# A change to a kernel

A Trainium2 kernel in raw Bass. Each change is traced through the code before it is run; then its result is given, and at the end why.

## The inputs

From the reference program:

~~~python
kernel_name = 'mk_xattn_seq_d1_seqx_r2_807a65'
~~~

The reference program's inputs, by name, type and shape:

~~~text
x: float32 [4, 2048, 512]
ctx_1024: float32 [4, 77, 512]
mask_1x1xSxS2_if1: int32 [1, 1, 2048, 77]
L0_xattn_Wq: float32 [512, 512]
L0_xattn_bq: float32 [512]
L0_xattn_Wk: float32 [512, 512]
L0_xattn_bk: float32 [512]
L0_xattn_Wv: float32 [512, 512]
L0_xattn_bv: float32 [512]
L0_xattn_Wo: float32 [512, 512]
L0_xattn_bo: float32 [512]
L0_xattn_ln_g: float32 [512]
L0_xattn_ln_b: float32 [512]
~~~

## The kernel

This version passes the check below. Parts that the changes do not touch are left out, as marked.

~~~python
from contextlib import ExitStack
import numpy as np
import concourse.bass as bass
from concourse import mybir
FP32 = mybir.dt.float32
FP32R = mybir.dt.float32r
BF16 = mybir.dt.bfloat16
I32 = mybir.dt.int32
ALU = mybir.AluOpType
ACT = mybir.ActivationFunctionType
AX = mybir.AxisListType
def xattn_program(nc, x, ctx, mask, Wq, bq, Wk, bk, Wv, bv, Wo, bo, ln_g, ln_b, out):
    B, S, D = x.shape
    SK = ctx.shape[1]
    H = 16
    DK = D // H
    P = 128
    C = D // P
    HG = H // C
    GK = HG * SK
    T = 4
    ROWS = T * P
    NB = B * S // ROWS
    NT = NB * T
    BB = S // ROWS
    MT = S // P
    HA = 4
    HV = H - HA
    RING = 3
    SCALE = float(np.sqrt(np.float32(DK)))
    NEG = -1e9 * SCALE
    LN_EPS = 1e-5
    SUM_EPS = 1e-9
    STEPS = NB + 3
    LOOP_FROM, LOOP_TO = 3, 3 + (NB - 3) // BB * BB
    x_rows = x.rearrange("b s d -> (b s) d").rearrange("(n p) d -> n p d", p=P)
    out_rows = out.rearrange("b s d -> (b s) d").rearrange("(n p) d -> n p d", p=P)
    es = ExitStack()
    with es:
        def sb(name, shape, dt):
            return es.enter_context(nc.sbuf_tensor(name, shape, dt))
        def sem(name):
            return es.enter_context(nc.semaphore(name))
        ident = sb("ident", [P, P], FP32)
        minus_half = sb("minus_half", [P, 1], FP32)
        ln_eps = sb("ln_eps", [P, 1], FP32)
        WqT_hi = sb("WqT_hi", [P, C, D], FP32R)
        WqT_lo = sb("WqT_lo", [P, C, D], FP32R)
        WoT_hi = sb("WoT_hi", [P, C, D], FP32R)
        WoT_lo = sb("WoT_lo", [P, C, D], FP32R)
        K_hi = sb("K_hi", [P, C, B, SK], FP32R)
        K_lo = sb("K_lo", [P, C, B, SK], FP32R)
        Kd_hi = sb("Kd_hi", [P, C, HG, SK], FP32R)
        Kd_lo = sb("Kd_lo", [P, C, HG, SK], FP32R)
        V_all = sb("V_all", [SK, B, D], FP32)
        V_now = sb("V_now", [SK, D], FP32)
        mask_f = sb("mask_f", [P, MT, SK], FP32)
        mask_bias = sb("mask_bias", [P, MT, SK], BF16)
        qk_bias = sb("qk_bias", [P, 2 * C], FP32)
        bo_row = sb("bo_row", [P, D], FP32)
        g_row = sb("g_row", [P, D], FP32)
        b_row = sb("b_row", [P, D], FP32)
        with nc.sbuf_tensor("WvT_lo", [P, RING, C, D], FP32R) as under_x_bo, \
                nc.sbuf_tensor("WvT_hi", [P, C, D], FP32R) as under_Y:
            WvT_lo, WvT_hi = under_x_bo[:, RING - 1, :, :], under_Y[:, :, :]
        x_bo = sb("x_bo", [P, RING, T, D], FP32)
        Y = sb("Y", [P, T, D], FP32)
        x_in = sb("x_in", [P, T, D], FP32)
        xT_hi = AT_hi = sb("xT_AT_hi", [P, C, ROWS], FP32R)
        xT_lo = AT_lo = sb("xT_AT_lo", [P, C, ROWS], FP32R)
        QT_hi = sb("QT_hi", [P, 2, C, ROWS], FP32R)
        QT_lo = sb("QT_lo", [P, 2, C, ROWS], FP32R)
        E = sb("E", [P, T, H, SK], FP32)
        PT = sb("PT", [P, H, ROWS], FP32)
        rowmax = sb("rowmax", [P, T, H], FP32)
        exp_bias = sb("exp_bias", [P, T, HA], FP32)
        rowsum = sb("rowsum", [P, T, H], FP32)
        rowsum_eps = sb("rowsum_eps", [P, T, H], FP32)
        inv_sum = sb("inv_sum", [P, T, H], FP32)
        bn = sb("bn", [P, T, 6], FP32)
        mean_var = sb("mean_var", [P, T, 2], FP32)
        var_eps = sb("var_eps", [P, T], FP32)
        rstd = sb("rstd", [P, T], FP32)
        W_nat = {n: PT[:, C * i:C * i + C, :] for i, n in enumerate("kvqo")}
        flat = E[:, :, :, :].rearrange("p t h k -> p (t h k)")
        ctx_nat = flat[0:SK, 0:B * D].rearrange("p (b d) -> p b d", b=B)
        qk_nat = flat[0:2 * C, B * D:B * D + P]
        bv_row = V_now[:, :]
        VT = PT[:, 0:C, 0:B * SK]
        ctxT_hi, ctxT_lo = (w[:, :, :].rearrange("p c d -> p (c d)")[:, 0:C * B * SK]
                            .rearrange("p (c n) -> p c n", c=C) for w in (WoT_hi, WoT_lo))
        W_hi = {"q": WqT_hi, "o": WoT_hi, "k": QT_hi[:, 1, :, :],
                "v": WvT_hi}
        W_lo = {"q": WqT_lo, "o": WoT_lo, "k": QT_lo[:, 1, :, :],
                "v": WvT_lo}
        mask_i = Y[:, :, :].rearrange("p t d -> p (t d)")[:, 0:MT * SK].bitcast(I32) \
            .rearrange("p (t k) -> p t k", t=MT)
        banks = [es.enter_context(nc.psum_tensor(f"bank{i}", [P, 4, 512], FP32)) if i == 0 else
                 es.enter_context(nc.psum_tensor(f"bank{i}", [P, 512], FP32)) for i in (0, 4, 5, 6, 7)]
        scores_ps, pt_ps_bank, *turn_banks = banks
        def prep_bank(n):
            if n >= EARLY:
                k = n - EARLY
                return turn_banks[0][:, :] if k < LATE_IN_TURN and k % 2 else pt_ps_bank[:, :]
            return scores_ps[:, n % 5, :] if n % 5 < 4 else pt_ps_bank[:, :]
        def pt_depth(s):
            return 4 if isinstance(s, int) and s == NB + 1 else 1
        def pt_bank(s, g):
            return scores_ps[:, g, :] if pt_depth(s) == 4 else pt_ps_bank[:, :]
        def out_bank(i):
            return turn_banks[i % 3][:, :]
        def xt_bank(i):
            return turn_banks[(T + i) % 3][:, :]
        def q_bank(g):
            return turn_banks[(2 * T + g) % 3][:, :]
        def av_bank(g):
            return turn_banks[(3 * T + g) % 3]
        w_loaded = {n: [sem(f"w{n}_loaded{i}") for i in range(C)] for n in "kvqo"}
        ctx_loaded = sem("ctx_loaded")
        qk_loaded = sem("qk_loaded")
        bv_loaded = sem("bv_loaded")
        bo_loaded = sem("bo_loaded")
        rows_loaded = sem("rows_loaded")
        mask_loaded = sem("mask_loaded")
        ident_zeroed = sem("ident_zeroed")
        ident_ready = sem("ident_ready")
        Kd_zeroed = sem("Kd_zeroed")
        prep_ps = sem("prep_ps")
        prep_act = sem("prep_act")
        prep_dve = sem("prep_dve")
        mask_ready = sem("mask_ready")
        x_loaded = [sem(f"x_loaded{i}") for i in range(T)]
        xt_ps = sem("xt_ps")
        xt_hi = sem("xt_hi")
        xt_lo = sem("xt_lo")
        x_bo_ready = sem("x_bo_ready")
        q_ps = sem("q_ps")
        q_hi = sem("q_hi")
        q_ready = sem("q_ready")
        kd_ready = sem("kd_ready")
        s_ps = sem("s_ps")
        biased = sem("biased")
        max_ready = sem("max_ready")
        exp_bias_ready = sem("exp_bias_ready")
        shifted = sem("shifted")
        exp_ready = sem("exp_ready")
        weighted = sem("weighted")
        sum_ready = sem("sum_ready")
        sum_eps_ready = sem("sum_eps_ready")
        inv_ready = sem("inv_ready")
        probs_ready = sem("probs_ready")
        pt_ps = sem("pt_ps")
        pt_ready = sem("pt_ready")
        v_ready = sem("v_ready")
        av_ps = sem("av_ps")
        at_hi = sem("at_hi")
        at_lo = sem("at_lo")
        out_ps = sem("out_ps")
        y_ready = sem("y_ready")
        bn_ready = sem("bn_ready")
        aggr_turn = sem("aggr_turn")
        stats_ready = sem("stats_ready")
        centered = sem("centered")
        var_eps_ready = sem("var_eps_ready")
        rstd_ready = sem("rstd_ready")
        scaled = sem("scaled")
        normed = sem("normed")
        finished = sem("finished")
        stored = [sem(f"stored{i}") for i in range(T)]
        block = es.enter_context(nc.Block())
        PREP = ([("bias", None, 0)] + [("wT", "q", i) for i in range(C)] + [("ctxT", None, c) for c in range(C)] +
                [("wT", "k", i) for i in range(C)] + [("K", None, g) for g in range(C)])
        EARLY = len(PREP)
        PREP += ([("wT", "v", i) for i in range(C)] + [("VT", None, g) for g in range(C)] +
                 [("V", None, b) for b in range(B)] +
                 [("wT", "o", i) for i in range(C)])
        LATE_IN_TURN = 2 * C
        FILLS_BEHIND = (2, 0, 0, 3, 4, 4, 4, 0)
        assert sum(FILLS_BEHIND) == EARLY and BB == 4
        def fills_behind(unit):
            at = sum(FILLS_BEHIND[:unit])
            return range(at, at + FILLS_BEHIND[unit])
        def readers(use):
            return {"bias": ("dve",), "V": ("dve",), "VT": ("act",)}.get(use[0], ("act", "dve"))
        def prep_count(engine, n):
            return sum(engine in readers(u) for u in PREP[:n])
        def dve_count(kind, w, c):
            return prep_count("dve", PREP.index((kind, w, c)) + 1)
        def valid(tile):
            return not isinstance(tile, int) or 0 <= tile < NT
        def has(b):
            return not isinstance(b, int) or 0 <= b < NB
        def is_last(s, i):
            return isinstance(s, int) and s == STEPS - 1 and i == T - 1
        def steps(engine, step):
            for s in range(1, LOOP_FROM):
                step(s, s % BB)
            with engine.Fori(0, (LOOP_TO - LOOP_FROM) // BB) as i:
                for k in range(LOOP_FROM, LOOP_FROM + BB):
                    step(BB * i + k, k % BB)
            for s in range(LOOP_TO, STEPS):
                step(s, s % BB)
        @block.sync
        def _(sp):
            def load_w(n, w, i):
                sp.dma_start(W_nat[n][:, i, :], w[i * P:i * P + P, :]).then_inc(w_loaded[n][i], 16)
            def load_x(i):
                sp.dma_start(x_in[:, i, :], x_rows[i]).then_inc(x_loaded[i], 16)
            def load_row(n, row, vector):
                sp.dma_start(row, vector.rearrange("(a n) -> a n", a=1).broadcast_to((row.shape[0], D))) \
                    .then_inc(n, 16)
            load_x(0), load_w("q", Wq, 0), load_x(1), load_x(2), load_x(3)
            for i in range(1, C):
                load_w("q", Wq, i)
            sp.dma_start(ctx_nat, ctx.rearrange("b k d -> k b d")).then_inc(ctx_loaded, 16)
            for i in range(C):
                load_w("k", Wk, i)
            load_row(bo_loaded, bo_row[:, :], bo)
            sp.dma_start(mask_i, mask.rearrange("a b (t p) k -> p (a b t) k", p=P)).then_inc(mask_loaded, 16)
            for i in range(C):
                load_w("v", Wv, i)
            load_row(bv_loaded, bv_row, bv)
            for i in range(C):
                load_w("o", Wo, i)
            load_row(rows_loaded, g_row[:, :], ln_g)
            load_row(rows_loaded, b_row[:, :], ln_b)
            def step(s, phase):
                b_out = s - 3
                b_next = s + 1
                def store(i):
                    if has(b_out):
                        if is_last(s, i):
                            sp.wait_ge(finished, 1)
                        else:
                            sp.wait_ge(normed, 4 * b_out + i + 1)
                        sp.dma_start(out_rows[bass.ds(4 * b_out + i, 1)].rearrange("a p d -> p (a d)"),
                                     Y[:, i, :]).then_inc(stored[i], 16)
                def load(i):
                    if has(s) and has(b_next):
                        sp.wait_ge(xt_ps, 4 * s + i + 1)
                        sp.wait_ge(x_bo_ready, 4 * s + i + 1)
                        sp.dma_start(x_in[:, i, :],
                                     x_rows[bass.ds(4 * b_next + i, 1)].rearrange("a p d -> p (a d)")) \
                            .then_inc(x_loaded[i], 16)
                load(0), load(1), load(2), store(0), store(1), load(3), store(2), store(3)
            step(0, 0)
            steps(sp, step)
            for i in range(T):
                sp.wait_ge(stored[i], 16 + 16 * NB)
        @block.tensor
        def _(pe):
            mm = nc.tensor.matmul
            def accumulate(bank, products):
                for n, (a, b) in enumerate(products):
                    last = mm(bank, a, b, start=(n == 0), stop=(n == len(products) - 1))
                return last
            def fill(n):
                kind, w, c = PREP[n]
                bank = prep_bank(n)
                k = n - EARLY
                if k < 0:
                    before = n - 5
                elif k < LATE_IN_TURN:
                    before = n - 2 if k >= 2 else EARLY - 1
                else:
                    before = n - 2 if k == LATE_IN_TURN else n - 1
                if k == 1:
                    pe.wait_ge(q_ready, 2)
                if before >= 0 and PREP[before][0] == "VT":
                    pe.wait_ge(prep_act, prep_count("act", before + 1))
                elif before >= 0:
                    pe.wait_ge(prep_dve, prep_count("dve", before + 1))
                if kind == "bias":
                    pe.wait_ge(qk_loaded, 32)
                    last = nc.tensor.transpose(bank[:, 0:2 * C], qk_nat, ident[0:2 * C, 0:2 * C])
                elif kind == "wT":
                    pe.wait_ge(w_loaded[w][c], 16)
                    for k in range(C):
                        last = nc.tensor.transpose(bank[:, k * P:k * P + P], W_nat[w][:, c, k * P:k * P + P],
                                                   ident[:, :])
                elif kind == "ctxT":
                    if c == 0:
                        pe.wait_ge(ctx_loaded, 16)
                    for b in range(B):
                        last = nc.tensor.transpose(bank[:, b * SK:b * SK + SK],
                                                   ctx_nat[:, b, c * P:c * P + P], ident[0:SK, 0:SK])
                elif kind == "K":
                    pe.wait_ge(prep_dve, max(dve_count("ctxT", None, C - 1), dve_count("wT", "k", c)))
                    products = [(W_hi["k"][:, k, c * P:c * P + P], ctxT_lo[:, k, :]) for k in range(C)]
                    products += [(W_lo["k"][:, k, c * P:c * P + P], ctxT_hi[:, k, :]) for k in range(C)]
                    products += [(W_hi["k"][:, k, c * P:c * P + P], ctxT_hi[:, k, :]) for k in range(C)]
                    last = accumulate(bank[:, 0:B * SK], products)
                elif kind == "VT":
                    pe.wait_ge(prep_dve, dve_count("wT", "v", c))
                    products = [(W_hi["v"][:, k, c * P:c * P + P], ctxT_lo[:, k, :]) for k in range(C)]
                    products += [(W_lo["v"][:, k, c * P:c * P + P], ctxT_hi[:, k, :]) for k in range(C)]
                    products += [(W_hi["v"][:, k, c * P:c * P + P], ctxT_hi[:, k, :]) for k in range(C)]
                    last = accumulate(bank[:, 0:B * SK], products)
                else:
                    pe.wait_ge(prep_act, prep_count("act", PREP.index(("VT", None, C - 1)) + 1))
                    for g in range(C):
                        last = nc.tensor.transpose(bank[0:SK, g * P:g * P + P], VT[:, g, c * SK:c * SK + SK],
                                                   ident[:, :])
                last.then_inc(prep_ps, 1)
            def step(s, phase):
                bx, bs, ba, bo_ = s, s - 1, s - 2, s - 3
                def XT(i):
                    if not has(bx):
                        return
                    pe.wait_ge(x_loaded[i], 16 * bx + 16)
                    if i < 3 and has(bo_):
                        pe.wait_ge(y_ready, 4 * bo_ + i + 2)
                    elif i < 3 and bx:
                        pe.wait_ge(q_ready, 4 * bx)
                    if isinstance(bx, int) and bx == 1 and i == 2:
                        pe.wait_ge(prep_act, prep_count("act", EARLY + LATE_IN_TURN))
                    if i == 3:
                        pe.wait_ge(xt_lo, 4 * bx + 1)
                    for k in range(C):
                        last = nc.tensor.transpose(xt_bank(i)[:, k * P:k * P + P], x_in[:, i, k * P:k * P + P],
                                                   ident[:, :])
                    last.then_inc(xt_ps, 1)
                def Q(g):
                    if not has(bx):
                        return
                    if g == 0:
                        pe.wait_ge(xt_lo, 4 * bx + 4)
                    if g == 3:
                        pe.wait_ge(q_ready, 4 * bx + 1)
                    if isinstance(bx, int) and bx == 0:
                        pe.wait_ge(prep_dve, dve_count("wT", "q", g))
                    last = accumulate(q_bank(g), [(w[:, k, g * P:g * P + P], r[:, k, :])
                                                  for w, r in ((WqT_lo, xT_hi), (WqT_hi, xT_lo), (WqT_hi, xT_hi))
                                                  for k in range(C)])
                    last.then_inc(q_ps, 1)
                def S(t, half):
                    if not has(bs):
                        return
                    tile = 4 * bs + t
                    if t == 0 and half == 0:
                        pe.wait_ge(q_ready, 4 * bs + 4)
                    if not isinstance(tile, int) or tile:
                        pe.wait_ge(biased, 2 * tile - 1 + half)
                    if t == 0 and phase == 1:
                        pe.wait_ge(kd_ready, 2 * (bs // BB) + half + 1)
                    for g in (2 * half, 2 * half + 1):
                        last = accumulate(scores_ps[:, g, 0:GK],
                                          [(q[:, (phase - 1) % 2, g, t * P:t * P + P],
                                            kd[:, g, :, :].rearrange("p j k -> p (j k)"))
                                           for q, kd in ((QT_lo, Kd_hi), (QT_hi, Kd_lo), (QT_hi, Kd_hi))])
                    last.then_inc(s_ps, 1)
                def PTr(t, g):
                    tile = 4 * bs + t - 3
                    if not valid(tile):
                        return
                    if g == 0:
                        pe.wait_ge(probs_ready, tile + 1)
                        if isinstance(tile, int) and tile == 0:
                            pe.wait_ge(prep_dve, prep_count("dve", len(PREP)))
                    if pt_depth(s) == 1 and (not isinstance(tile, int) or tile or g):
                        pe.wait_ge(pt_ready, 4 * tile + g)
                    elif pt_depth(s) == 4:
                        if t == 0:
                            pe.wait_ge(biased, 2 * NT)
                        else:
                            pe.wait_ge(pt_ready, 4 * tile + g - 3)
                    for j in range(HG):
                        last = nc.tensor.transpose(pt_bank(s, g)[0:SK, j * P:j * P + P],
                                                   E[:, (t + 1) % 4, HG * g + j, :], ident[:, :])
                    last.then_inc(pt_ps, 1)
                def AV(g):
                    if not has(ba):
                        return
                    if g == 0:
                        pe.wait_ge(pt_ready, 16 * ba + 16)
                        if phase == 2:
                            pe.wait_ge(v_ready, ba // BB + 1)
                    if g == 3:
                        pe.wait_ge(at_lo, 4 * ba + 1)
                    elif has(bx):
                        pe.wait_ge(q_ready, 4 * bx + g + 2)
                    elif has(bo_):
                        pe.wait_ge(y_ready, 4 * bo_ + (4, 2, 3)[g])
                    for j in range(HG):
                        h = HG * g + j
                        last = mm(av_bank(g)[DK * j:DK * j + DK, :], V_now[:, DK * h:DK * h + DK],
                                  PT[0:SK, h, :], start=True, stop=True, tile_position=(0, DK * j))
                    last.then_inc(av_ps, 1)
                def OUT(i):
                    if not has(bo_):
                        return
                    if i == 0:
                        pe.wait_ge(at_lo, 4 * bo_ + 4)
                    if i == 3:
                        pe.wait_ge(y_ready, 4 * bo_ + 1)
                    last = accumulate(out_bank(i), [(a[:, k, i * P:i * P + P], w[:, k, :])
                                                    for a, w in ((AT_hi, WoT_lo), (AT_lo, WoT_hi), (AT_hi, WoT_hi))
                                                    for k in range(C)])
                    last.then_inc(out_ps, 1)
                def late(n):
                    fill(EARLY + n)
                if isinstance(s, int) and s == 0:
                    for unit in range(2 * T):
                        XT(unit) if unit < T else Q(unit - T)
                        for n in fills_behind(unit):
                            fill(n)
                    pe.wait_ge(prep_dve, prep_count("dve", EARLY))
                    return
                if isinstance(s, int) and s == 1:
                    late(0), late(1), S(0, 0), late(2), S(0, 1), late(3), XT(0), S(1, 0), late(4), S(1, 1)
                    late(5), late(6), late(7), S(2, 0), late(8), XT(1), XT(2), late(9), XT(3), late(10)
                    S(2, 1), late(11), S(3, 0), late(12), Q(0), late(13), Q(1), late(14), Q(2), late(15), Q(3)
                    PTr(3, 0), S(3, 1), PTr(3, 1), PTr(3, 2), PTr(3, 3)
                    return
                if isinstance(s, int) and s == 2:
                    XT(0), S(0, 0), PTr(0, 0), XT(1), S(0, 1), PTr(0, 1), XT(2), XT(3), PTr(0, 2), S(1, 0)
                    S(1, 1), PTr(0, 3), Q(0), PTr(1, 0), Q(1), PTr(1, 1), S(2, 0), PTr(1, 2), S(2, 1)
                    PTr(1, 3), Q(2), PTr(2, 0), PTr(2, 1), S(3, 0), PTr(2, 2), S(3, 1), PTr(2, 3), Q(3), AV(0)
                    PTr(3, 0), AV(1), PTr(3, 1), AV(2), PTr(3, 2), AV(3), PTr(3, 3)
                    return
                if isinstance(s, int) and s == NB:
                    S(0, 0), PTr(0, 0), S(0, 1), PTr(0, 1), OUT(0), PTr(0, 2), S(1, 0), PTr(0, 3), OUT(1)
                    PTr(1, 0), S(1, 1), PTr(1, 1), OUT(2), PTr(1, 2), S(2, 0), PTr(1, 3), OUT(3), PTr(2, 0)
                    S(2, 1), PTr(2, 1), S(3, 0), PTr(2, 2), S(3, 1), PTr(2, 3), AV(0), PTr(3, 0), AV(1)
                    PTr(3, 1), AV(2), PTr(3, 2), AV(3), PTr(3, 3)
                    return
                if isinstance(s, int) and s == NB + 1:
                    PTr(0, 0), PTr(0, 1), PTr(0, 2), PTr(0, 3), OUT(0), OUT(1), OUT(2), OUT(3), PTr(1, 0)
                    PTr(1, 1), PTr(1, 2), PTr(1, 3), PTr(2, 0), PTr(2, 1), PTr(2, 2), PTr(2, 3), AV(0), AV(1)
                    AV(2), AV(3)
                    return
                if isinstance(s, int) and s == NB + 2:
                    OUT(0), OUT(1), OUT(2), OUT(3)
                    return
                S(0, 0), S(0, 1), PTr(0, 0), OUT(0), PTr(0, 1), S(1, 0), S(1, 1), PTr(0, 2), OUT(1), PTr(0, 3)
                OUT(2), PTr(1, 0), OUT(3), PTr(1, 1), XT(0), XT(1), PTr(1, 2), XT(2), S(2, 0), PTr(1, 3)
                XT(3), S(2, 1), S(3, 0), PTr(2, 0), Q(0), PTr(2, 1), Q(1), PTr(2, 2), Q(2), S(3, 1), PTr(2, 3)
                Q(3), AV(0), PTr(3, 0), AV(1), PTr(3, 1), AV(2), PTr(3, 2), AV(3), PTr(3, 3)
            pe.wait_ge(ident_ready, 1)
            step(0, 0)
            steps(pe, step)
        @block.scalar
        def _(act):
            cp = nc.scalar.activation
            act.dma_start(qk_nat[0:C, :], bq.rearrange("(g p) -> g p", p=P)).then_inc(qk_loaded, 16)
            act.dma_start(qk_nat[C:2 * C, :], bk.rearrange("(g p) -> g p", p=P)).then_inc(qk_loaded, 16)
            act.wait_ge(ident_zeroed, 3)
            cp(rstd[:, 0:1], minus_half[:, :], ACT.Exp)
            def fill_out(n):
                kind, w, c = PREP[n]
                if "act" not in readers(PREP[n]):
                    return
                bank = prep_bank(n)
                act.wait_ge(prep_ps, n + 1)
                if (kind, w, c) == ("wT", "v", 0):
                    act.wait_ge(mask_ready, 2)
                if kind == "K":
                    last = cp(K_hi[:, c, :, :].rearrange("p b k -> p (b k)"), bank[:, 0:B * SK],
                              ACT.Identity, bias=qk_bias[:, C + c:C + c + 1])
                elif kind == "VT":
                    last = cp(VT[:, c, :], bank[:, 0:B * SK], ACT.Copy)
                elif kind == "ctxT":
                    last = cp(ctxT_hi[:, c, :], bank[:, 0:B * SK], ACT.Copy)
                else:
                    last = cp(W_hi[w][:, :, c * P:c * P + P], bank.rearrange("p (k r) -> p k r", k=C), ACT.Copy)
                last.then_inc(prep_act, 1)
            def step(s, phase):
                bx, bs, ba, bo_ = s, s - 1, s - 2, s - 3
                def XT_hi(i):
                    if not has(bx):
                        return
                    act.wait_ge(xt_ps, 4 * bx + i + 1)
                    cp(xT_hi[:, :, i * P:i * P + P], xt_bank(i).rearrange("p (k r) -> p k r", k=C),
                       ACT.Copy).then_inc(xt_hi, 1)
                def Q_hi(g):
                    if not has(bx):
                        return
                    act.wait_ge(q_ps, 4 * bx + g + 1)
                    cp(QT_hi[:, phase % 2, g, :], q_bank(g), ACT.Identity, bias=qk_bias[:, g:g + 1]).then_inc(q_hi, 1)
                def K_copy(half):
                    if phase != 0 or not has(s):
                        return
                    if isinstance(s, int) and s == 0:
                        act.wait_ge(prep_dve, dve_count("K", None, 2 * half + 1))
                    else:
                        act.wait_ge(s_ps, 8 * s - 1 + half)
                    groups = slice(2 * half, 2 * half + 2)
                    for src, dst in ((K_hi, Kd_hi), (K_lo, Kd_lo)):
                        for j in range(HG):
                            rows = slice(DK * j, DK * j + DK)
                            last = cp(dst[rows, groups, j, :],
                                      src[rows, groups, bass.ds(s // BB, 1), :]
                                      .rearrange("p g b k -> p g (b k)").bitcast(FP32), ACT.Copy)
                    last.then_inc(kd_ready, 1)
                def exponent(t):
                    tile = 4 * bs + t - 1
                    if not valid(tile):
                        return
                    act.wait_ge(shifted, tile + 1)
                    act.wait_ge(exp_bias_ready, tile + 1)
                    i = (t + 3) % 4
                    for h in range(HV, H):
                        cp(E[:, i, h, :], E[:, i, h, :], ACT.Exp, scale=1.0 / SCALE,
                           bias=exp_bias[:, i, h - HV:h - HV + 1])
                    e = E[:, i, 0:HV, :]
                    cp(e, e, ACT.Exp, scale=1.0 / SCALE).then_inc(exp_ready, 1)
                def PT_out(t, g):
                    tile = 4 * bs + t - 3
                    if not valid(tile):
                        return
                    act.wait_ge(pt_ps, 4 * tile + g + 1)
                    i = (t + 1) % 4
                    cp(PT[0:SK, HG * g:HG * g + HG, i * P:i * P + P],
                       pt_bank(s, g)[0:SK, :].rearrange("p (j r) -> p j r", j=HG), ACT.Copy).then_inc(pt_ready, 1)
                def V_copy():
                    if phase != 2 or not has(ba):
                        return
                    if isinstance(ba, int) and ba == 0:
                        act.wait_ge(prep_dve, dve_count("V", None, B - 1))
                    else:
                        act.wait_ge(av_ps, 4 * ba)
                    cp(V_now[:, :], V_all[:, bass.ds(ba // BB, 1), :].rearrange("p b d -> p (b d)"),
                       ACT.Copy).then_inc(v_ready, 1)
                def AV_hi(g):
                    if not has(ba):
                        return
                    act.wait_ge(av_ps, 4 * ba + g + 1)
                    cp(AT_hi[:, g, :], av_bank(g)[:, :], ACT.Copy).then_inc(at_hi, 1)
                def LN_scale(i):
                    if not has(bo_):
                        return
                    act.wait_ge(centered, 4 * bo_ + i + 1)
                    act.wait_ge(rstd_ready, 4 * bo_ + i + 1)
                    cp(Y[:, i, :], Y[:, i, :], ACT.Copy, scale=rstd[:, i:i + 1]).then_inc(scaled, 1)
                def late_hi(n):
                    fill_out(EARLY + n)
                if isinstance(s, int) and s == 0:
                    act.wait_ge(Kd_zeroed, 2)
                    for unit in range(2 * T):
                        if unit == T:
                            act.wait_ge(prep_dve, 1)
                        XT_hi(unit) if unit < T else Q_hi(unit - T)
                        for n in fills_behind(unit):
                            fill_out(n)
                            if PREP[n] == ("K", None, 1):
                                K_copy(0)
                            if PREP[n] == ("K", None, 3):
                                K_copy(1)
                    return
                if isinstance(s, int) and s == 1:
                    late_hi(0), late_hi(1), late_hi(2), late_hi(3), XT_hi(0), late_hi(4), late_hi(5)
                    late_hi(6), late_hi(7), exponent(1), XT_hi(1), XT_hi(2), exponent(2), XT_hi(3)
                    late_hi(12), late_hi(13), Q_hi(0), Q_hi(1), late_hi(14), exponent(3), Q_hi(2), late_hi(15)
                    PT_out(3, 0), Q_hi(3), PT_out(3, 1), PT_out(3, 2), PT_out(3, 3)
                    return
                if isinstance(s, int) and s == 2:
                    XT_hi(0), PT_out(0, 0), XT_hi(1), PT_out(0, 1), XT_hi(2), XT_hi(3), PT_out(0, 2)
                    exponent(0), PT_out(0, 3), exponent(1), PT_out(1, 0), PT_out(1, 1), PT_out(1, 2)
                    exponent(2), PT_out(1, 3), Q_hi(0), Q_hi(1), PT_out(2, 0), Q_hi(2), PT_out(2, 1), V_copy()
                    PT_out(2, 2), PT_out(2, 3), exponent(3), Q_hi(3), PT_out(3, 0), AV_hi(0), AV_hi(1)
                    PT_out(3, 1), PT_out(3, 2), AV_hi(2), AV_hi(3), PT_out(3, 3)
                    return
                if isinstance(s, int) and s == NB:
                    PT_out(0, 0), exponent(0), PT_out(0, 1), PT_out(0, 2), PT_out(0, 3), exponent(1)
                    PT_out(1, 0), PT_out(1, 1), PT_out(1, 2), PT_out(1, 3), exponent(2), PT_out(2, 0)
                    PT_out(2, 1), LN_scale(0), PT_out(2, 2), LN_scale(1), PT_out(2, 3), exponent(3)
                    PT_out(3, 0), AV_hi(0), PT_out(3, 1), AV_hi(1), PT_out(3, 2), AV_hi(2), AV_hi(3)
                    PT_out(3, 3), LN_scale(2), LN_scale(3)
                    return
                if isinstance(s, int) and s == NB + 1:
                    PT_out(0, 0), PT_out(0, 1), PT_out(0, 2), exponent(0), PT_out(0, 3), PT_out(1, 0)
                    PT_out(1, 1), PT_out(1, 2), PT_out(1, 3), PT_out(2, 0), PT_out(2, 1), PT_out(2, 2)
                    PT_out(2, 3), LN_scale(0), AV_hi(0), AV_hi(1), LN_scale(1), AV_hi(2), AV_hi(3)
# ... lines 574 to 587 left out
        def _(dve):
            tt = nc.vector.tensor_tensor
            for i in range(T):
                dve.sem_inc(stored[i], 16)
            for kd in (Kd_hi, Kd_lo):
                nc.vector.memset(kd[:, :, :, :].bitcast(FP32), 0.0).then_inc(Kd_zeroed, 1)
            def fill_out(n):
                kind, w, c = PREP[n]
# ... lines 596 to 611 left out
                elif kind == "V":
                    dve.wait_ge(bv_loaded, 16)
                    last = tt(V_all[:, c, :], bank[0:SK, :], bv_row, ALU.add)
                else:
                    dve.wait_ge(prep_act, prep_count("act", n + 1))
                    cols = slice(c * P, c * P + P)
                    last = tt(W_lo[w][:, :, cols], bank.rearrange("p (k r) -> p k r", k=C),
                              W_hi[w][:, :, cols].bitcast(FP32), ALU.subtract)
                last.then_inc(prep_dve, 1)
            def masks():
                dve.wait_ge(mask_loaded, 16)
                nc.vector.tensor_copy(mask_f[:, :, :], mask_i).then_inc(mask_ready, 1)
                dve.wait_ge(mask_ready, 1)
                nc.vector.tensor_scalar(mask_bias[:, :, :], mask_f[:, :, :], 0.0, NEG,
                                        ALU.is_equal, ALU.mult).then_inc(mask_ready, 1)
            def step(s, phase):
                bx, bs, ba, bo_ = s, s - 1, s - 2, s - 3
                def XT_lo(i):
                    if not has(bx):
                        return
                    dve.wait_ge(xt_hi, 4 * bx + i + 1)
                    cols = slice(i * P, i * P + P)
                    tt(xT_lo[:, :, cols], xt_bank(i).rearrange("p (k r) -> p k r", k=C),
                       xT_hi[:, :, cols].bitcast(FP32), ALU.subtract).then_inc(xt_lo, 1)
                def Q_lo(g):
                    if not has(bx):
                        return
                    dve.wait_ge(q_hi, 4 * bx + g + 1)
                    nc.vector.scalar_tensor_tensor(out=QT_lo[:, phase % 2, g, :], in0=q_bank(g),
                                                   scalar=qk_bias[:, g:g + 1],
                                                   in1=QT_hi[:, phase % 2, g, :].bitcast(FP32),
                                                   op0=ALU.add, op1=ALU.subtract).then_inc(q_ready, 1)
                def bias(t, half):
                    tile = 4 * bs + t
                    if not valid(tile):
                        return
                    dve.wait_ge(s_ps, 2 * tile + half + 1)
                    if half == 0 and (not isinstance(tile, int) or tile >= 4):
                        dve.wait_ge(pt_ps, 4 * tile - 12)
                    tt(E[:, t, 2 * HG * half:2 * HG * half + 2 * HG, :].rearrange("p (g j) k -> p g j k", g=2),
                       scores_ps[:, 2 * half:2 * half + 2, 0:GK].rearrange("p g (j k) -> p g j k", j=HG),
                       mask_bias[:, bass.ds(bs % BB * T + t, 1), :].unsqueeze(2).broadcast_to((P, 2, HG, SK)),
                       ALU.add).then_inc(biased, 1)
                def row_max(t):
                    tile = 4 * bs + t
                    if not valid(tile):
                        return
                    dve.wait_ge(biased, 2 * tile + 2)
                    nc.vector.tensor_reduce(out=rowmax[:, t, :], in_=E[:, t, :, :], op=ALU.max, axis=AX.X) \
                        .then_inc(max_ready, 1)
                def shift(t):
                    tile = 4 * bs + t
                    if not valid(tile):
                        return
                    dve.wait_ge(max_ready, tile + 1)
                    nc.vector.tensor_scalar(exp_bias[:, t, :], rowmax[:, t, HV:H], -1.0 / SCALE, None, ALU.mult) \
                        .then_inc(exp_bias_ready, 1)
                    e = E[:, t, 0:HV, :]
                    tt(e, e, rowmax[:, t, 0:HV].unsqueeze(2).broadcast_to((P, HV, SK)), ALU.subtract) \
                        .then_inc(shifted, 1)
                def row_sum(t):
                    tile = 4 * bs + t - 2
                    if not valid(tile):
                        return
                    i = (t + 2) % 4
                    dve.wait_ge(weighted, tile + 1)
                    nc.vector.tensor_reduce(out=rowsum[:, i, :], in_=E[:, i, :, :], op=ALU.add, axis=AX.X) \
                        .then_inc(sum_ready, 1)
                def sum_eps(t):
                    tile = 4 * bs + t - 2
                    if not valid(tile):
                        return
                    i = (t + 2) % 4
                    dve.wait_ge(sum_ready, tile + 1)
                    nc.vector.tensor_scalar(rowsum_eps[:, i, :], rowsum[:, i, :], SUM_EPS, None, ALU.add) \
                        .then_inc(sum_eps_ready, 1)
                def inverse(t):
                    tile = 4 * bs + t - 2
                    if not valid(tile):
                        return
                    i = (t + 2) % 4
                    dve.wait_ge(sum_eps_ready, tile + 1)
                    nc.vector.reciprocal(inv_sum[:, i, :], rowsum_eps[:, i, :]).then_inc(inv_ready, 1)
                def AV_lo(g):
                    if not has(ba):
                        return
                    dve.wait_ge(at_hi, 4 * ba + g + 1)
                    tt(AT_lo[:, g, :], av_bank(g)[:, :], AT_hi[:, g, :].bitcast(FP32), ALU.subtract) \
                        .then_inc(at_lo, 1)
                def residual(i):
                    if not has(bo_):
                        return
                    tile = 4 * bo_ + i
                    dve.wait_ge(out_ps, tile + 1)
                    dve.wait_ge(x_bo_ready, tile + 1)
                    dve.wait_ge(stored[i], 16 + 16 * bo_)
                    tt(Y[:, i, :], out_bank(i),
                       x_bo[:, bass.ds(bo_ % RING, 1), i, :].rearrange("p r d -> p (r d)"), ALU.add) \
                        .then_inc(y_ready, 1)
                def stats(i):
                    if not has(bo_):
                        return
                    dve.wait_ge(y_ready, 4 * bo_ + i + 1)
                    nc.vector.bn_stats(bn[:, i, :], Y[:, i, :]).then_inc(bn_ready, 1)
                def aggregate(i):
                    if not has(bo_):
                        return
                    dve.wait_ge(bn_ready, 4 * bo_ + i + 1)
                    dve.sem_inc(aggr_turn, 1)
                    nc.vector.bn_aggr(mean_var[:, i, :], bn[:, i, :]).then_inc(stats_ready, 1)
                def center(i):
                    if not has(bo_):
                        return
                    dve.wait_ge(stats_ready, 4 * bo_ + i + 1)
                    nc.vector.scalar_tensor_tensor(out=Y[:, i, :], in0=Y[:, i, :], scalar=mean_var[:, i, 0:1],
                                                   in1=g_row[:, :], op0=ALU.subtract, op1=ALU.mult) \
                        .then_inc(centered, 1)
                def finish(i):
                    tile = 4 * bo_ + i
                    dve.wait_ge(centered, tile + 1)
                    dve.wait_ge(rstd_ready, tile + 1)
                    nc.vector.scalar_tensor_tensor(out=Y[:, i, :], in0=Y[:, i, :], scalar=rstd[:, i:i + 1],
                                                   in1=b_row[:, :], op0=ALU.mult, op1=ALU.add) \
                        .then_inc(finished, 1)
                def late_lo(n):
                    fill_out(EARLY + n)
                if isinstance(s, int) and s == 0:
                    for unit in range(2 * T):
                        XT_lo(unit) if unit < T else Q_lo(unit - T)
                        if unit == 2 * T - 2:
                            masks()
# ... lines 743 to 793 left out
        def _(pool):
# ... lines 795 to 800 left out
            pool.wait_ge(bo_loaded, 16)
            def step(s, phase):
                bx, bs, bo_ = s, s - 1, s - 3
                def add_bo(i):
                    if not has(bx):
                        return
                    pool.wait_ge(x_loaded[i], 16 * bx + 16)
                    if not isinstance(bx, int) or bx >= RING:
                        pool.wait_ge(y_ready, 4 * (bx - RING) + i + 1)
                    nc.gpsimd.tensor_tensor(out=x_bo[:, bass.ds(bx % RING, 1), i, :].rearrange("p r d -> p (r d)"),
                                            in0=x_in[:, i, :], in1=bo_row[:, :], op=ALU.add) \
                        .then_inc(x_bo_ready, 1)
                def weigh(t):
                    tile = 4 * bs + t - 1
                    if not valid(tile):
                        return
                    pool.wait_ge(exp_ready, tile + 1)
                    e = E[:, (t + 3) % 4, :, :]
                    b_tile = (bs * T + t - 1) % MT
                    nc.gpsimd.tensor_tensor(out=e, in0=e, in1=mask_f[:, bass.ds(b_tile, 1), :]
                                            .broadcast_to((P, H, SK)), op=ALU.mult).then_inc(weighted, 1)
                def normalise(t):
                    tile = 4 * bs + t - 2
                    if not valid(tile):
                        return
                    i = (t + 2) % 4
                    pool.wait_ge(inv_ready, tile + 1)
                    e = E[:, i, :, :]
                    nc.gpsimd.tensor_tensor(out=e, in0=e, in1=inv_sum[:, i, :].unsqueeze(2)
                                            .broadcast_to((P, H, SK)), op=ALU.mult).then_inc(probs_ready, 1)
                def inv_std(i):
                    if not has(bo_):
                        return
                    tile = 4 * bo_ + i
                    pool.wait_ge(stats_ready, tile + 1)
                    nc.gpsimd.tensor_tensor(out=var_eps[:, i:i + 1], in0=mean_var[:, i, 1:2], in1=ln_eps[:, :],
                                            op=ALU.add).then_inc(var_eps_ready, 1)
                    pool.wait_ge(var_eps_ready, tile + 1)
                    nc.gpsimd.tensor_tensor(out=rstd[:, i:i + 1], in0=var_eps[:, i:i + 1],
                                            in1=minus_half[:, :], op=ALU.pow).then_inc(rstd_ready, 1)
                def add_beta(i):
                    if not has(bo_):
                        return
                    pool.wait_ge(scaled, 4 * bo_ + i + 1)
                    nc.gpsimd.tensor_tensor(out=Y[:, i, :], in0=Y[:, i, :], in1=b_row[:, :], op=ALU.add) \
                        .then_inc(normed, 1)
# ... lines 847 to 877 left out
_INPUTS = ["x", "ctx_1024", "mask_1x1xSxS2_if1", "L0_xattn_Wq", "L0_xattn_bq", "L0_xattn_Wk", "L0_xattn_bk",
           "L0_xattn_Wv", "L0_xattn_bv", "L0_xattn_Wo", "L0_xattn_bo", "L0_xattn_ln_g", "L0_xattn_ln_b"]
def kernel(**inputs):
    import concourse.bacc as bacc
    from concourse.bass_utils import run_bass_kernel_spmd
    nc = bacc.Bacc("TRN2", target_bir_lowering=False, num_devices=1, dynamic_dma_scratch_size=1024)
    arrays, args = {}, []
    for name in _INPUTS:
        a = np.ascontiguousarray(inputs[name])
        arrays[f"in_{name}"] = a
        args.append(nc.dram_tensor(f"in_{name}", a.shape, mybir.dt.from_np(a.dtype), kind="ExternalInput").ap())
    out = nc.dram_tensor("out_y", inputs["x"].shape, FP32, kind="ExternalOutput").ap()
# ... lines 890 to 893 left out
~~~

## The check

Each version is built for the chip and then run in the instruction-level simulator with its race detector on. The run must end, and the outputs must be finite and agree with the reference within bounds. A version can fail by a data race, a semaphore race, a deadlock, NaN or inf, wrong values, a read of memory that it has not written, or a refusal by the build. The simulator fills memory that was never written with NaN and refuses most reads of bytes that still belong to an earlier tile.

## Change 1, to the kernel above

~~~diff
--- before.py
+++ after.py
@@ -1,3 +1,4 @@
+import itertools
 from contextlib import ExitStack
 import numpy as np
 import concourse.bass as bass
@@ -18,6 +19,9 @@
     C = D // P
     HG = H // C
     GK = HG * SK
+    HP = HG // 2
+    GP = HP * SK
+    PR = HP * DK
     T = 4
     ROWS = T * P
     NB = B * S // ROWS
@@ -50,8 +54,8 @@
         WoT_lo = sb("WoT_lo", [P, C, D], FP32R)
         K_hi = sb("K_hi", [P, C, B, SK], FP32R)
         K_lo = sb("K_lo", [P, C, B, SK], FP32R)
-        Kd_hi = sb("Kd_hi", [P, C, HG, SK], FP32R)
-        Kd_lo = sb("Kd_lo", [P, C, HG, SK], FP32R)
+        Kd_hi = sb("Kd_hi", [P, C, HP, SK], FP32R)
+        Kd_lo = sb("Kd_lo", [P, C, HP, SK], FP32R)
         V_all = sb("V_all", [SK, B, D], FP32)
         V_now = sb("V_now", [SK, D], FP32)
         mask_f = sb("mask_f", [P, MT, SK], FP32)
@@ -188,6 +192,9 @@
             return prep_count("dve", PREP.index((kind, w, c)) + 1)
         def valid(tile):
             return not isinstance(tile, int) or 0 <= tile < NT
+        def head_at(place):
+            half, p, e, j = place // (2 * HG), place // HG % 2, place // HP % 2, place % HP
+            return HG * (2 * half + e) + HP * p + j
         def has(b):
             return not isinstance(b, int) or 0 <= b < NB
         def is_last(s, i):
@@ -204,6 +211,11 @@
         def _(sp):
             def load_w(n, w, i):
                 sp.dma_start(W_nat[n][:, i, :], w[i * P:i * P + P, :]).then_inc(w_loaded[n][i], 16)
+            def load_wo(i):
+                for a, e in itertools.product(range(2), range(2)):
+                    sp.dma_start(W_nat["o"][:, i, :].rearrange("r (a p e x) -> r a p e x", a=2, p=2, e=2)[:, a, :, e, :],
+                                 Wo[i * P:i * P + P, :].rearrange("r (a e p x) -> r a e p x", a=2, e=2, p=2)[:, a, e, :, :]) \
+                        .then_inc(w_loaded["o"][i], 16)
             def load_x(i):
                 sp.dma_start(x_in[:, i, :], x_rows[i]).then_inc(x_loaded[i], 16)
             def load_row(n, row, vector):
@@ -221,7 +233,7 @@
                 load_w("v", Wv, i)
             load_row(bv_loaded, bv_row, bv)
             for i in range(C):
-                load_w("o", Wo, i)
+                load_wo(i)
             load_row(rows_loaded, g_row[:, :], ln_g)
             load_row(rows_loaded, b_row[:, :], ln_b)
             def step(s, phase):
@@ -274,7 +286,7 @@
                     pe.wait_ge(qk_loaded, 32)
                     last = nc.tensor.transpose(bank[:, 0:2 * C], qk_nat, ident[0:2 * C, 0:2 * C])
                 elif kind == "wT":
-                    pe.wait_ge(w_loaded[w][c], 16)
+                    pe.wait_ge(w_loaded[w][c], 64 if w == "o" else 16)
                     for k in range(C):
                         last = nc.tensor.transpose(bank[:, k * P:k * P + P], W_nat[w][:, c, k * P:k * P + P],
                                                    ident[:, :])
@@ -343,11 +355,15 @@
                         pe.wait_ge(biased, 2 * tile - 1 + half)
                     if t == 0 and phase == 1:
                         pe.wait_ge(kd_ready, 2 * (bs // BB) + half + 1)
-                    for g in (2 * half, 2 * half + 1):
-                        last = accumulate(scores_ps[:, g, 0:GK],
-                                          [(q[:, (phase - 1) % 2, g, t * P:t * P + P],
-                                            kd[:, g, :, :].rearrange("p j k -> p (j k)"))
-                                           for q, kd in ((QT_lo, Kd_hi), (QT_hi, Kd_lo), (QT_hi, Kd_hi))])
+                    for e in range(2):
+                        g = 2 * half + e
+                        for n, (q, kd) in enumerate(((QT_lo, Kd_hi), (QT_hi, Kd_lo), (QT_hi, Kd_hi))):
+                            for p in range(2):
+                                rows = slice(PR * p, PR * p + PR)
+                                last = mm(scores_ps[:, 2 * half + p, GP * e:GP * e + GP],
+                                          q[rows, (phase - 1) % 2, g, t * P:t * P + P],
+                                          kd[rows, g, :, :].rearrange("p j k -> p (j k)"),
+                                          start=(n == 0), stop=(n == 2), tile_position=(PR * p, 0))
                     last.then_inc(s_ps, 1)
                 def PTr(t, g):
                     tile = 4 * bs + t - 3
@@ -382,9 +398,9 @@
                     elif has(bo_):
                         pe.wait_ge(y_ready, 4 * bo_ + (4, 2, 3)[g])
                     for j in range(HG):
-                        h = HG * g + j
+                        h = head_at(HG * g + j)
                         last = mm(av_bank(g)[DK * j:DK * j + DK, :], V_now[:, DK * h:DK * h + DK],
-                                  PT[0:SK, h, :], start=True, stop=True, tile_position=(0, DK * j))
+                                  PT[0:SK, HG * g + j, :], start=True, stop=True, tile_position=(0, DK * j))
                     last.then_inc(av_ps, 1)
                 def OUT(i):
                     if not has(bo_):
@@ -488,7 +504,7 @@
                     for src, dst in ((K_hi, Kd_hi), (K_lo, Kd_lo)):
                         for j in range(HG):
                             rows = slice(DK * j, DK * j + DK)
-                            last = cp(dst[rows, groups, j, :],
+                            last = cp(dst[rows, groups, j % HP, :],
                                       src[rows, groups, bass.ds(s // BB, 1), :]
                                       .rearrange("p g b k -> p g (b k)").bitcast(FP32), ACT.Copy)
                     last.then_inc(kd_ready, 1)
~~~

### Trace

1. The diff, in order.
   - `import itertools`, plus constants `HP`, `GP`, `PR`.
   - `Kd_hi`/`Kd_lo` shrink from `[P, C, HG, SK]` to `[P, C, HP, SK]`.
   - `head_at(place)` maps a score position to a head.
   - `load_wo` loads `Wo` with permuted columns into `W_nat["o"]`, four DMAs per row chunk, on `w_loaded["o"][i]`.
   - The `wT` wait becomes 64 for `"o"`.
   - `S` becomes 64-row matmuls into `scores_ps` bank `2*half + p`, columns `GP*e`.
   - `AV` takes `V_now` by `head_at` and `PT` by position.
   - `K_copy` writes slot `j % HP`.

2. Numbers. `[P, ROWS]` slices of `PT` hold rows of width D, and ROWS = 4·128 = 512, so D = 512. Then C = 4, DK = 32, HG = 4, HP = 2, PR = 64, GP = 2·SK, GK = 4·SK. The old code put GK columns in one bank, so 2·GP = GK fits as before. SBUF only shrinks.

3. Does `Kd` still hold a block diagonal?
   - `K_copy` with j = 0, 1, 2, 3 writes rows 0–31 slot 0, 32–63 slot 1, 64–95 slot 0 and 96–127 slot 1.
   - In rows 0–63, slot 0 must be zero in rows 32–63 and slot 1 zero in rows 0–31. Those bytes come from `nc.vector.memset(kd[:, :, :, :].bitcast(FP32), 0.0)`, which covers the new shape whole. No later copy touches them.
   - ScalarE waits `Kd_zeroed` 2 before its first copy.
   - Source and destination are both [32, 2, SK], starting at partitions 0, 32, 64 and 96. The block structure holds.

4. Order of `Kd` reuse. For s = 4, `K_copy(0)` waits `s_ps` 8·4−1 = 31, which is tile 15's half 0, the last reader of groups 0 and 1. `K_copy(1)` waits 32. The new `S(t, half)` still reads `kd[rows, g]` only for `g = 2 * half + e`. The reads of each half stay inside its groups, and `kd_ready` is still awaited at `phase == 1`. The old batch is read before it is replaced.

5. Are the matmul operands legal? The stationary operand is `q[rows, …]`, 64 partitions by 128 columns; the moving one is `kd[rows, g]`, 64 by 2·SK. Both start at partition 0 or 64, and `tile_position=(PR * p, 0)` names the same row. The output starts at partition 0 and spans 128 partitions, giving column tile 0. The Trainium skill's TensorE page requires the tile position to match the operands' start partitions at 0/32/64/96, which is met. Float32r operands are paired on both sides and the output is fp32 PSUM.

6. Could row tiles collide in a bank? For half = 0 the issue order is e=0: n=0 p=0 → bank 0, p=1 → bank 1, and so on, then e=1 into the same banks at columns GP..2GP. Bank 0 sees only row tile 0 and bank 1 only row tile 64; half = 1 does the same in banks 2 and 3. The Trainium skill's PSUM page warns of two different row tiles writing one bank × quadrant at the same time. Here concurrent tiles always have different banks.

7. Do the accumulation flags break? In bank 0, columns 0..GP receive start, middle, stop with e=0. Only then does e=1 issue `start=(n == 0)` at columns GP. That start clears bits over the whole bank, but clears no data, and the e=0 group gets no further matmul. Between p=0 and p=1 the banks differ, so interleaving them opens one group per bank. All three products are added for each column range.

8. Does the single `last.then_inc(s_ps, 1)` cover both row tiles? The last matmul is e=1, n=2, p=1; matmuls in bank 0 sit on another row group and precede it. The TensorE page states that matmuls start and end in program order even when tiles overlap, and that an increment on the last tile is sound. So `s_ps` implies banks 2·half and 2·half+1 are complete.

9. Bank reuse against VectorE. `bias(t, half)` reads `scores_ps[:, 2*half:2*half+2, 0:GK]`. For tile 1, `S(1,0)` waits `biased` 1 and `S(1,1)` waits 2, which are tile 0's two halves. Last tile NT−1: waits 2·NT−3 and 2·NT−2. At step NB+1 `PTr` takes those banks after `biased` 2·NT. For tile 0, the early prep reads of banks 0–3 are closed by `pe.wait_ge(prep_dve, prep_count("dve", EARLY))`; each such fill has a VectorE reader that for `K`/`wT` follows ScalarE's copy. `K`'s VectorE lines are left out (`fill_out`), but the change does not touch them.

10. Where does each score land? `bias` flattens bank p, then column block (e, j), into place = 8·half + 4·p + 2·e + j. Row half p of group g = 2·half + e holds heads 4·g + 2·p + j. `head_at` computes `HG * (2 * half + e) + HP * p + j`. Place 2: half 0, p 0, e 1, j 0 → head 4; bank 0 columns from GP hold group 1 rows 0–63, head 4. Place 5 (p 1, e 0, j 1) → head 3, group 0 rows 96–127. Place 15 → 15. They agree.

11. Does softmax care about the order? Row maximum, shift, exponent with `HV:H`, mask multiply, sum and normalise all work per place, and the mask is broadcast over heads. `exp_bias` is indexed by the same places it is computed from. No per-head constant enters.

12. `AV`: `PT[0:SK, HG * g + j, :]` is the place's probabilities, and `V_now` columns start at `DK * h` with h from `head_at`. Place 2 gives j=2 of g=0, V columns 128–159, output rows 64–95. So `AT` rows are in place order, and `WoT` must match.

13. `load_wo`: destination index ((a·2+p)·2+e)·64 + x, source ((a·2+e)·2+p)·64 + x, where 64 = HP·DK. Place 2 is destination column 64 (a=0, p=0, e=1), source column 128 = head 4. Place 5 starts at 160 = 128+32 (p=1, e=0, x=32), source 64+32 = 96, head 3. The four (a, e) pairs with both p cover all 512 columns once. Each DMA side is [128, 2, 64], partition in dim 0 and last dim contiguous.

14. Is 64 the right count? Four DMAs of 16 increment `w_loaded["o"][i]`, and nothing printed increments it otherwise. Two DMAs in flight sharing a semaphore spoil only intermediate thresholds; this wait asks for the full total, so no partial sum meets it. The `q`, `k` and `v` waits stay at 16 with one DMA each.

15. Bytes under `W_nat["o"]`: `PT[:, 12:16, :]`, not overlapping `VT` at `PT[:, 0:4]`. First `PT_out` writes follow `PTr` tile 0, which waits `prep_dve` for all of PREP, hence after the `o` transposes. Reads and overwrites are ordered.

16. Weighing. The permutation closes through scores, V and Wo, and no wait count is left stale. The riskiest new access is the pair of 64-row tiles writing PSUM concurrently; `scores_ps[:, 2 * half + p, …]` gives each its own bank. The residual doubt is builder treatment of float32r row tiles. The forecast is a pass.

Verdict before the run: it passes the check (chance of passing: 88 in 100).

### Result

The version passed the check. It also gave the right result on a Trainium2 chip.

## Why change 1 passed

A near version failed with a data race:

~~~text
RaceCondition: Single-core race (core 0)
WRITE(PT) without proper synchronization with prior op READ(PT) which is PE instruction #650, but this WRITE is only synchronized with PE instructions through #649.
Prior Instruction I-1247 :  PE Matmult wait:S[q_ready]>=11 out=[dt.float32@bank6_set:[[512, 32], [1, 512]]] in=[dt.float32@PT_set+1024:[[8192, 77], [1, 512]], dt.float32@V_now_set+128:[[512, 77], [1, 32]]] start_tensor_calc=True stop_tensor_calc=True tile_size=(128, 32) tile_position=(0, 0) 
[cut]
~~~

From that version to this one (the hunks that bear on the fault; one other is left out):

~~~diff
--- before.py
+++ after.py
@@ -192,7 +193,7 @@
         def valid(tile):
             return not isinstance(tile, int) or 0 <= tile < NT
-        def place(h):
-            g, p, e = h // HG, h % HG // HP, h % HP
-            return HG * (g // 2 * 2 + p) + HP * (g % 2) + e
+        def head_at(place):
+            half, p, e, j = place // (2 * HG), place // HG % 2, place // HP % 2, place % HP
+            return HG * (2 * half + e) + HP * p + j
         def has(b):
             return not isinstance(b, int) or 0 <= b < NB
@@ -211,4 +212,9 @@
             def load_w(n, w, i):
                 sp.dma_start(W_nat[n][:, i, :], w[i * P:i * P + P, :]).then_inc(w_loaded[n][i], 16)
+            def load_wo(i):
+                for a, e in itertools.product(range(2), range(2)):
+                    sp.dma_start(W_nat["o"][:, i, :].rearrange("r (a p e x) -> r a p e x", a=2, p=2, e=2)[:, a, :, e, :],
+                                 Wo[i * P:i * P + P, :].rearrange("r (a e p x) -> r a e p x", a=2, e=2, p=2)[:, a, e, :, :]) \
+                        .then_inc(w_loaded["o"][i], 16)
             def load_x(i):
                 sp.dma_start(x_in[:, i, :], x_rows[i]).then_inc(x_loaded[i], 16)
@@ -228,5 +234,5 @@
             load_row(bv_loaded, bv_row, bv)
             for i in range(C):
-                load_w("o", Wo, i)
+                load_wo(i)
             load_row(rows_loaded, g_row[:, :], ln_g)
             load_row(rows_loaded, b_row[:, :], ln_b)
@@ -281,5 +287,5 @@
                     last = nc.tensor.transpose(bank[:, 0:2 * C], qk_nat, ident[0:2 * C, 0:2 * C])
                 elif kind == "wT":
-                    pe.wait_ge(w_loaded[w][c], 16)
+                    pe.wait_ge(w_loaded[w][c], 64 if w == "o" else 16)
                     for k in range(C):
                         last = nc.tensor.transpose(bank[:, k * P:k * P + P], W_nat[w][:, c, k * P:k * P + P],
@@ -393,7 +399,7 @@
                         pe.wait_ge(y_ready, 4 * bo_ + (4, 2, 3)[g])
                     for j in range(HG):
-                        h = HG * g + j
+                        h = head_at(HG * g + j)
                         last = mm(av_bank(g)[DK * j:DK * j + DK, :], V_now[:, DK * h:DK * h + DK],
-                                  PT[0:SK, place(h), :], start=True, stop=True, tile_position=(0, DK * j))
+                                  PT[0:SK, HG * g + j, :], start=True, stop=True, tile_position=(0, DK * j))
                     last.then_inc(av_ps, 1)
                 def OUT(i):
~~~

The place most easily broken is the reuse of `PT`. On the tensor queue `AV(g)` stands directly before `PTr(3, g)`, and `PT_out(3, g)` overwrites `PT[0:SK, HG * g:HG * g + HG, …]` after `act.wait_ge(pt_ps, 4 * tile + g + 1)`. That wait covers `AV(g)`, because the Trainium skill's TensorE page has matmuls complete in program order. It covers nothing of `AV(g + 1)`. So `AV(g)` must read no group before g, and `PT[0:SK, HG * g + j, :]` reads group g alone.

The near version read `PT[0:SK, place(h), :]` with h = 4·g + j. For h = 4, `place` gives 2, a slice of group 0 read by `AV(1)`. The message fits: `PT_set+1024` is 2·512, `V_now_set+128` is 4·32, `bank6` is `av_bank(1)`, and `q_ready` 11 is 4·2 + 1 + 2, hence step 2. There `PTr(3, 0)` precedes `AV(1)`. The writer is cut; likely it is `PT_out(3, 0)`, synchronized only through #649.

This version keeps each group's places and moves the permutation into `head_at` for V. `load_wo` permutes the columns of Wo to match, and the wait of 64 counts its four DMAs. The rule comes from the message and the code's queue order.

The trace in hindsight. Steps 10, 12 and 13 decide the values: place 2 is head 4 in the scores, in V and in Wo. Step 12 quotes the deciding read, `PT[0:SK, HG * g + j, :]`, but never sets it against the next block's `PT_out(3, g)`. Step 15 orders only the first `PT_out` writes after the `o` transposes, so the hazard the near version met went untested, and step 16 named the PSUM row tiles as riskiest. The pass settles the float32r row tiles: the build takes them, and the chip result was right. Step 9 notes the left-out VectorE lines without resting the change on them.

To carry over. When a change permutes which slices a consumer reads from a buffer that is refilled group by group, check that each consumer step still reads only groups whose refill is ordered behind it.
